# A change to a kernel

A Trainium2 kernel in Tile for eight cores. Each change is traced through the code before it is run; then its result is given, and at the end why.

## The inputs

From the reference program:

~~~python
kernel_name = 'mk_macaron_d1_jaxref_r8_90a7e0'
_drawn_inputs = setup_float32
def setup_float32(seed: int=0):
    np.random.seed(seed)
    _w = jnp.asarray
    def _L0_attn_setup():
        import jax, jax.numpy as jnp
        import numpy as np
        N_HEAD = 16
        EPS = 1e-05
        ROPE_BASE = 10000.0
        key = jax.random.key(0)
        ks = jax.random.split(key, 6)
        B, T, C = (2, 256, 128)
        s = 0.02
        return {'x': jax.random.normal(ks[0], (B, T, C), dtype=jnp.float32), 'wq': jax.random.normal(ks[1], (C, C), dtype=jnp.float32) * s, 'wk': jax.random.normal(ks[2], (C, C), dtype=jnp.float32) * s, 'wv': jax.random.normal(ks[3], (C, C), dtype=jnp.float32) * s, 'wproj': jax.random.normal(ks[4], (C, C), dtype=jnp.float32) * s, 'g_rms': jnp.ones((C // N_HEAD,), dtype=jnp.float32)}
    _L0_attn_in = _L0_attn_setup()
    def _L0_ffn_setup():
        import jax, jax.numpy as jnp
        import numpy as np
        D_MODEL, D_FF, N_EXP = (128, 512, 8)
        key = jax.random.key(0)
        ks = jax.random.split(key, 8)
        s = lambda fan_in: 1.0 / np.sqrt(fan_in)
        x = jax.random.normal(ks[0], (4, 256, D_MODEL), dtype=jnp.float32)
        Wr = jax.random.uniform(ks[1], (N_EXP, D_MODEL), jnp.float32, -s(D_MODEL), s(D_MODEL))
        br = jax.random.uniform(ks[2], (N_EXP,), jnp.float32, -s(D_MODEL), s(D_MODEL))
        W1 = jax.random.uniform(ks[3], (N_EXP, D_FF, D_MODEL), jnp.float32, -s(D_MODEL), s(D_MODEL))
        b1 = jax.random.uniform(ks[4], (N_EXP, D_FF), jnp.float32, -s(D_MODEL), s(D_MODEL))
        W2 = jax.random.uniform(ks[5], (N_EXP, D_MODEL, D_FF), jnp.float32, -s(D_FF), s(D_FF))
        b2 = jax.random.uniform(ks[6], (N_EXP, D_MODEL), jnp.float32, -s(D_FF), s(D_FF))
        return {'x': x, 'Wr': Wr, 'br': br, 'W1': W1, 'b1': b1, 'W2': W2, 'b2': b2}
    _L0_ffn_in = _L0_ffn_setup()
    _d = {'L0_attn_x': _L0_attn_in['x'], 'L0_attn_wq': _L0_attn_in['wq'], 'L0_attn_wk': _L0_attn_in['wk'], 'L0_attn_wv': _L0_attn_in['wv'], 'L0_attn_wproj': _L0_attn_in['wproj'], 'L0_attn_g_rms': _L0_attn_in['g_rms'], 'L0_ffn_Wr': _L0_ffn_in['Wr'], 'L0_ffn_br': _L0_ffn_in['br'], 'L0_ffn_W1': _L0_ffn_in['W1'], 'L0_ffn_b1': _L0_ffn_in['b1'], 'L0_ffn_W2': _L0_ffn_in['W2'], 'L0_ffn_b2': _L0_ffn_in['b2']}
    _x0 = _d['L0_attn_x']
    _d['L0_attn_x'] = jax.random.normal(jax.random.fold_in(jax.random.key(0), 1), (16, 256, 128), dtype=_x0.dtype)
    del _x0
    return _d
def setup_float32(seed=0):
    import zlib
    import numpy as np
    out = dict(_drawn_inputs(seed))
    spreads = {'L0_attn_g_rms': (1.0, 0.6)}
    factors = {'L0_attn_wq': 6.196, 'L0_attn_wk': 8.0, 'L0_attn_wv': 5.443, 'L0_attn_wproj': 5.307}
    for name, (base, spread) in spreads.items():
        noise = np.random.default_rng([zlib.crc32(name.encode()), seed]).standard_normal(out[name].shape)
        drawn = base * np.exp(spread * noise) if base else spread * noise
        out[name] = jnp.asarray(drawn.astype(out[name].dtype))
    for name, factor in factors.items():
        out[name] = (out[name] * factor).astype(out[name].dtype)
    return out
def setup_inputs():
    return {k: jnp.asarray(v).astype(jnp.bfloat16) for k, v in setup_float32(0).items()}
~~~

## The kernel

This version passes the check below.

~~~python
import numpy as np
import ml_dtypes
import concourse.bass as bass
from concourse import mybir
F32 = mybir.dt.float32
BF16 = mybir.dt.bfloat16
F16 = mybir.dt.float16
OP = mybir.AluOpType
AF = mybir.ActivationFunctionType
AX = mybir.AxisListType
EPS = 1e-5
C1, C2 = 80, 96
G2MAX = 27.0
SH = 0.25
RSQ8 = float(1.0 / np.sqrt(8.0))
def input_shard_spec():
    m = ("core_a", "core_b", "hbm")
    return {"L0_attn_x": (m, None, None), "L0_ffn_W1": (m, None, None), "L0_ffn_W2": (m, None, None),
            "L0_ffn_b1": (m, None)}
def _tables():
    p = np.arange(128)
    inv = (1.0 / 10000.0 ** (np.arange(0, 8, 2, dtype=np.float32) / np.float32(8))).astype(np.float32)
    pos = (2 * p[:, None] + np.arange(2)[None, :]).astype(np.float32)
    fr = (pos[:, :, None] * inv).astype(np.float32)
    cos, sin = np.cos(fr), np.sin(fr)
    ct = np.concatenate([cos, cos], -1).reshape(128, 16)
    st = np.concatenate([sin, -sin], -1).reshape(128, 16)
    row0 = np.zeros((128, 128)); row0[0] = 1
    ce = np.zeros((128, 64)); ce[0, 0:32] = np.tile(C1 * np.arange(8), 4); ce[0, 32:64] = np.tile(C2 * np.arange(8), 4)
    cbf = np.concatenate([np.eye(128), p[:, None] < p[None, :], np.ones((128, 128)), row0, ce, ct, st], 1)
    hm = np.stack([((p // 8) % 4 == i) for i in range(4)], 1)
    return np.concatenate([cbf, hm], 1).astype(ml_dtypes.bfloat16)
def kernel(tc, ins, outs):
    nc = tc.nc
    cbf_np = _tables()
    NB = cbf_np.shape[1]
    cbf_d = nc.inline_tensor(cbf_np, name="cbf")
    V, S, P, T, G = nc.vector, nc.scalar, nc.sync, nc.tensor, nc.gpsimd
    GRP = [list(range(8))]
    with tc.tile_pool(name="sb", bufs=1) as sb, tc.tile_pool(name="wk", bufs=1) as wk, \
            tc.tile_pool(name="ps", bufs=1, space=bass.MemoryType.PSUM) as psp:
        uid = [0]
        def pst(b, dt=F32, nb=1):
            uid[0] += 1
            return psp.tile([128, nb * (512 if dt == F32 else 1024)], dt, name="pb%d_%d" % (b, uid[0]), offset=b * 2048)
        def copy(eng, out, in_):
            (S.copy if eng is S else eng.tensor_copy)(out, in_)
        x_in = ins["L0_attn_x"]
        xb = sb.tile([128, 4, 128], BF16, name="xb")
        cb = sb.tile([128, NB], BF16, name="cb")
        slotc = sb.tile([128, 16], F32, name="slotc")
        hm = sb.tile([128, 4], F32, name="hm")
        ident32 = sb.tile([128, 128], F32, name="ident32")
        iota = sb.tile([128, 8 * C2], F16, name="iota")
        wr = sb.tile([8, 128], BF16, name="wr")
        brb = sb.tile([128, 8], BF16, name="brb")
        gb = sb.tile([128, 8], BF16, name="gb")
        w1 = sb.tile([128, 4, 128], BF16, name="w1")
        w2 = sb.tile([128, 512], BF16, name="w2")
        b1c = sb.tile([128, 4], BF16, name="b1c")
        b2b = sb.tile([128, 1024], BF16, name="b2b")
        wqkv = sb.tile([128, 4, 128], BF16, name="wqkv")
        S.preload_act_table_set("natural_log_exp_and_others")
        P.dma_start(out=w1[:], in_=ins["L0_ffn_W1"][0, :, :].rearrange("(p c) d -> p c d", c=4))
        P.dma_start(out=b1c[:], in_=ins["L0_ffn_b1"][0, :].rearrange("(p c) -> p c", c=4))
        P.dma_start(out=cb[:], in_=cbf_d[:, :])
        P.dma_start(out=xb[:].rearrange("p (s j) d -> p s (j d)", s=2), in_=x_in[:, :, :].rearrange("s (p j) d -> p s (j d)", j=2))
        P.dma_start(out=wr[:], in_=ins["L0_ffn_Wr"][:, :])
        P.dma_start(out=w2[:], in_=ins["L0_ffn_W2"][0, :, :])
        P.dma_start(out=brb[:], in_=ins["L0_ffn_br"][:].partition_broadcast(128))
        P.dma_start(out=b2b[0:C2, :], in_=ins["L0_ffn_b2"][:, :].rearrange("e f -> (e f)").partition_broadcast(C2))
        for k, nm in enumerate(("wq", "wk", "wv", "wproj")):
            P.dma_start(out=wqkv[:, k, :], in_=ins["L0_attn_" + nm][:, :])
        P.dma_start(out=gb[:], in_=ins["L0_attn_g_rms"][:].partition_broadcast(128))
        ident, tri, ones, row0 = cb[:, 0:128], cb[:, 128:256], cb[:, 256:384], cb[:, 384:512]
        ce, ct, st = cb[:, 512:576], cb[:, 576:592], cb[:, 592:608]
        for k, c in enumerate((C1, C2)):
            G.iota(slotc[:, 8 * k:8 * k + 8], [[c, 8]], base=0, channel_multiplier=1, allow_small_or_imprecise_dtypes=True)
        G.iota(iota[:], [[1, 8 * C2]], base=0, channel_multiplier=0, allow_small_or_imprecise_dtypes=True)
        epst = sb.tile([128, 1], F32, name="epst")
        V.memset(epst[:], EPS)
        mhalf = sb.tile([128, 1], F32, name="mhalf")
        V.memset(mhalf[:], -0.5)
        I32 = mybir.dt.int32
        cnt = sb.tile([128, 4, 8], F32, name="cnt")
        cap = sb.tile([128, 4, 8], F32, name="cap")
        bad = sb.tile([128, 44], F32, name="bad")
        bsum = sb.tile([128, 4], F32, name="bsum")
        badm = sb.tile([16, 1], F32, name="badm")
        bade = sb.tile([16, 8, 1], F32, name="bade")
        badi = sb.tile([16, 1], I32, name="badi")
        G.memset(cap[:, 0:2, :], float(C1))
        G.memset(cap[:, 2:4, :], float(C2))
        def check_g():
            G.tensor_tensor(bad[:, 36:44], gb[:], gb[:], OP.mult)
            G.tensor_scalar(bad[:, 36:44], bad[:, 36:44], G2MAX, None, OP.is_gt)
        def check_routes():
            V.tensor_tensor(bad[:, 0:32], cnt[:].rearrange("p r e -> p (r e)"), cap[:].rearrange("p r e -> p (r e)"), OP.is_gt)
            V.tensor_reduce(bsum[:], cnt[:], AX.X, OP.add)
            V.tensor_scalar(bad[:, 32:36], bsum[:], 256.0, None, OP.not_equal)
            V.tensor_reduce(badm[:], bad[0:16, :], AX.X, OP.max)
        vaug = [sb.tile([128, 2, 16, 9], BF16, name="vaug%d" % s) for s in range(2)]
        for s in range(2):
            G.memset(vaug[s][:], 1.0)
        G.tensor_copy(hm[:], cb[:, 608:612])
        G.tensor_copy(ident32[:], ident)
        wrT = sb.tile([128, 8], F32, name="wrT")
        wrTb = sb.tile([128, 8], BF16, name="wrTb")
        wrc = sb.tile([128, 8], F32, name="wrc")
        wrhi = sb.tile([128, 8], BF16, name="wrhi")
        wrlo = sb.tile([128, 8], BF16, name="wrlo")
        def prep_router():
            t = pst(2, BF16)
            T.transpose(t[:, 0:8], wr[:], ident[0:8, 0:8])
            S.copy(wrTb[:], t[:, 0:8])
            S.copy(wrT[:], t[:, 0:8])
            yield
            t = pst(6)
            T.matmul(t[:, 0:8], ones, wrTb[:], start=True, stop=True)
            yield
            V.scalar_tensor_tensor(wrc[:], t[:, 0:8], -1.0 / 128, wrT[:], OP.mult, OP.add)
            yield
            V.tensor_copy(wrhi[:], wrc[:])
            yield
            V.tensor_tensor(wrlo[:], wrc[:], wrhi[:], OP.subtract)
            yield
        w1T = sb.tile([128, 8, 512], BF16, name="w1T")
        w2T = sb.tile([128, 8, 512], BF16, name="w2T")
        w1m = sb.tile([128, 512], BF16, name="w1m")
        w2m = sb.tile([128, 512], BF16, name="w2m")
        w1f = sb.tile([128, 4, 128], BF16, name="w1f")
        rs = sb.tile([128, 4], F32, name="rs")
        ident2 = sb.tile([128, 128], BF16, name="ident2")
        b1k = sb.tile([128, 4], F32, name="b1k")
        junk = sb.tile([128, 128], BF16, name="junk")
        def prep_w1a():
            V.tensor_reduce(rs[:, 0:2], w1[:, 0:2, :], AX.X, OP.add)
            V.tensor_scalar(b1k[:], b1c[:], 1.0 / (128 * SH), None, OP.mult)
            for c in (2, 3):
                S.activation(junk[:], w1[:, c, :], AF.Copy, scale=-1.0 / 128, accum_out=rs[:, c:c + 1])
            V.scalar_tensor_tensor(rs[:, 0:2], rs[:, 0:2], -1.0 / 128, b1k[:, 0:2], OP.mult, OP.add)
            V.tensor_tensor(rs[:, 2:4], rs[:, 2:4], b1k[:, 2:4], OP.add)
            for c in range(4):
                if c < 2:
                    V.tensor_scalar(w1f[:, c, :], w1[:, c, :], rs[:, c:c + 1], None, OP.add)
                else:
                    S.activation(w1f[:, c, :], w1[:, c, :], AF.Identity, bias=rs[:, c:c + 1])
        def prep_w2():
            t = pst(7, BF16)
            w2v = w2[:].rearrange("d (p c) -> d c p", c=4)
            for c in range(4):
                T.transpose(t[:, c * 128:(c + 1) * 128], w2v[:, c, :], ident)
            S.copy(w2m[:], t[:, 0:512])
        def prep_w1b():
            t = [pst(3, BF16), pst(4, BF16)]
            for c in range(4):
                T.transpose(t[c // 2][:, (c % 2) * 128:(c % 2 + 1) * 128], w1f[:, c, :], ident)
            V.tensor_copy(w1m[:, 0:256], t[0][:, 0:256])
            S.copy(w1m[:, 256:512], t[1][:, 0:256])
        def send_w():
            with tc.collective(replica_groups=GRP, shared_outs=[w1T[:], w2T[:]], sems=2) as cc:
                sa, sb_ = cc.sems
                cc.remote_dma_broadcast_einops(w1T[:], w1m[:], remote_sem=sa, repeat="R p f -> S p R f")
                cc.remote_dma_broadcast_einops(w2T[:], w2m[:], remote_sem=sb_, repeat="R p f -> S p R f")
                cc.wait_inc(sa, 16, acquire=[w1T[:]])
                cc.wait_inc(sb_, 16, acquire=[w2T[:]])
        wT = sb.tile([128, 4, 128], BF16, name="wT")
        wall = sb.tile([128, 640], BF16, name="wall")
        gct = sb.tile([128, 2, 8], BF16, name="gct")
        gst = sb.tile([128, 2, 8], BF16, name="gst")
        gsw = sb.tile([128, 8], BF16, name="gsw")
        wphi = sb.tile([128, 8], BF16, name="wphi")
        wplo = sb.tile([128, 8], BF16, name="wplo")
        def prep_attn():
            t = pst(3, BF16)
            for k in range(4):
                T.transpose(t[:, k * 128:(k + 1) * 128], wqkv[:, k, :], ident)
            V.tensor_copy(wT[:].rearrange("p k d -> p (k d)"), t[:, 0:512])
            yield
            t = pst(0)
            wv = wT[:].rearrange("p k d -> p (k d)")
            T.matmul(t[:, 0:384], ones, wv[:, 0:384], start=True, stop=True)
            T.matmul(t[:, 384:392], wqkv[:, 3, :], wrhi[:], start=True, stop=False)
            T.matmul(t[:, 384:392], wqkv[:, 3, :], wrlo[:], start=False, stop=True)
            V.scalar_tensor_tensor(wall[:, 0:256], t[:, 0:256], -1.0 / 128, wv[:, 0:256], OP.mult, OP.add)
            V.scalar_tensor_tensor(wall[:, 512:640], t[:, 256:384], -1.0 / 128, wv[:, 256:384], OP.mult, OP.add)
            V.tensor_copy(wphi[:], t[:, 384:392])
            V.tensor_tensor(wplo[:], t[:, 384:392], wphi[:], OP.subtract)
            wv_ = wall[:, 0:256].rearrange("p (h a b) -> p h a b", a=2, b=4)
            ws_ = wall[:, 256:512].rearrange("p (h a b) -> p h a b", a=2, b=4)
            for a in range(2):
                G.tensor_copy(ws_[:, :, a, :], wv_[:, :, 1 - a, :])
            check_g()
            G.tensor_copy(gsw[:, 0:4], gb[:, 4:8])
            G.tensor_copy(gsw[:, 4:8], gb[:, 0:4])
            G.tensor_tensor(gct[:], ct.rearrange("p (j k) -> p j k", j=2), gb[:].unsqueeze(1).to_broadcast([128, 2, 8]), OP.mult)
            G.tensor_tensor(gst[:], st.rearrange("p (j k) -> p j k", j=2), gsw[:].unsqueeze(1).to_broadcast([128, 2, 8]), OP.mult)
            yield
        def warm(n):
            d = pst(4)
            for _ in range(n):
                T.matmul(d[:], ident, cb[:, 0:512], start=True, stop=True)
        def wt(s, shape, dt, name, bufs=1):
            return wk.tile(shape, dt, name=name + str(s), tag=name + str(s), bufs=bufs)
        def bnstats(s, X, n):
            mv = wt(s, [128, n, 2], F32, "mv")
            st6 = wt(s, [128, n, 6], F32, "st6")
            for i in range(n):
                V.bn_stats(st6[:, i, :], X[:, i, :])
            for i in range(n):
                V.bn_aggr(mv[:, i, :], st6[:, i, :])
            return mv
        def route(seqs, X, first, bk, out, C, f, xeng=None, dge=None, dbe=S, xpe=V, pool=False):
            s0, n = seqs[0], 2 * len(seqs)
            lnv = wt(s0, [128, n], F32, "lnv")
            rstd = wt(s0, [128, n], F32, "rstd")
            std = wt(s0, [128, n], F32, "std")
            mv = wt(s0, [128, n, 2], F32, "mv")
            st6 = wt(s0, [128, n, 6], F32, "st6")
            for i in range(n):
                V.bn_stats(st6[:, i, :], X[:, i, :])
                if first:
                    yield
            for i in range(n):
                V.bn_aggr(mv[:, i, :], st6[:, i, :])
            def rsd():
                S.activation(lnv[:], mv[:, :, 1], AF.Ln, bias=epst[:])
                S.activation(std[:], lnv[:], AF.Exp, scale=0.5)
                S.activation(rstd[:], lnv[:], AF.Exp, scale=-0.5)
            bias = wt(s0, [128, n, 8], F32, "lbias")
            if first:
                XT = wt(s0, [128, n * 128], BF16, "XT16")
                t = pst(bk[0], BF16)
                t2 = pst(bk[1], BF16)
                for i in range(n):
                    T.transpose((t if i < 2 else t2)[:, (i % 2) * 128:(i % 2 + 1) * 128], X[:, i, :], ident)
                S.copy(XT[:, 0:256], t[:, 0:256])
                V.tensor_copy(XT[:, 256:512], t2[:, 0:256])
                yield
                rsd()
                yield
                lgp = pst(bk[2])
                for i in range(n):
                    xt_i = XT[:, i * 128:(i + 1) * 128]
                    T.matmul(lgp[:, i * 8:i * 8 + 8], xt_i, wrhi[:], start=True, stop=False)
                    T.matmul(lgp[:, i * 8:i * 8 + 8], xt_i, wrlo[:], start=False, stop=True)
                V.tensor_tensor(bias[:], std[:].unsqueeze(2).to_broadcast([128, n, 8]), brb[:].unsqueeze(1).to_broadcast([128, n, 8]), OP.mult)
            else:
                yield
                lgp = lgy[s0]
                if pool:
                    ve = rsqrt_pool(s0, mv[:, :, 1], rstd[:])
                    yield
                    V.tensor_tensor(std[:], ve[:], rstd[:], OP.mult)
                else:
                    rsd()
                for i in range(n):
                    V.scalar_tensor_tensor(bias[:, i, :], brb[:], std[:, i:i + 1], lgx[s0][:, i, :], OP.mult, OP.add)
            nsh = wt(s0, [128, n], F32, "nsh")
            xh = wt(s0, [128, n, 128], BF16, "xh")
            lg = wt(s0, [128, n, 8], F32, "lg")
            V.tensor_tensor(lg[:], lgp[:, 0:8 * n].rearrange("p (i e) -> p i e", e=8), bias[:], OP.add)
            mx = wt(s0, [128, n], F32, "mx")
            V.tensor_reduce(mx[:], lg[:], AX.X, OP.max)
            oh = wt(s0, [128, n, 8], BF16, "oh")
            V.tensor_tensor(oh[:], lg[:], mx[:].unsqueeze(2).to_broadcast([128, n, 8]), OP.is_equal)
            V.scalar_tensor_tensor(nsh[:], std[:], -SH, mv[:, :, 0], OP.mult, OP.add)
            if first:
                V.scalar_tensor_tensor(nsh[:], nsh[:], -1.0, rstd[:], OP.mult, OP.mult)
                for i in range(n):
                    S.activation(xh[:, i, :], X[:, i, :], AF.Identity, bias=nsh[:, i:i + 1], scale=rstd[:, i:i + 1])
            else:
                for i in range(n):
                    xeng.tensor_scalar(xh[:, i, :], X[:, i, :], nsh[:, i:i + 1], rstd[:, i:i + 1], OP.subtract, OP.mult)
            yield
            rk = pst(bk[1] if first else bk[2])
            r = rk[:, 0:8 * n]
            T.matmul(r, row0, ce[:, 32 * f:32 * f + 8 * n], start=True, stop=False, skip_group_check=True)
            T.matmul(r, tri, oh[:].rearrange("p i e -> p (i e)"), start=False, stop=False, skip_group_check=True)
            for k in range(n // 2):
                T.matmul(rk[:, 16 * k + 8:16 * k + 16], ones, oh[:, 2 * k, :], start=False, stop=True, skip_group_check=True)
            for k in range(n // 2):
                for i in range(2):
                    T.matmul(lgp[:, 64 + 8 * k:72 + 8 * k], ones, oh[:, 2 * k + i, :], start=(i == 0), stop=(i == 1), skip_group_check=True)
            dm = wt(s0, [128, n, 8], F32, "dm")
            V.tensor_tensor(dm[:], r.rearrange("p (i e) -> p i e", e=8), oh[:], OP.mult)
            dest = wt(s0, [128, n], F32, "dest")
            V.tensor_reduce(dest[:], dm[:], AX.X, OP.add)
            V.tensor_copy(cnt[:, 2 * f + s0:2 * f + s0 + n // 2, :], lgp[:, 64:64 + 4 * n].rearrange("p (k e) -> p k e", e=8))
            yield
            Pm, dg = {}, {}
            for k, s in enumerate(seqs):
                Pm[s] = wt(s, [128, 2, 8 * C2], BF16, "Pm")[:, :, 0:8 * C]
                for i in range(2):
                    V.tensor_scalar(Pm[s][:, i, :], iota[:, 0:8 * C], dest[:, 2 * k + i:2 * k + i + 1], None, OP.is_equal)
                out[s] = (wt(s, [128, 8 * C2], BF16, "xps"), wt(s, [128, 256], F16, "db"))
                if not first:
                    yield
                    dg[s] = dest_diag(s, dest[:, 2 * k:2 * k + 2], dge)
            if first:
                for k, s in enumerate(seqs):
                    dg[s] = dest_diag(s, dest[:, 2 * k:2 * k + 2], V if k == 0 else G)
            yield
            for k, s in enumerate(seqs):
                xp = [pst(bk[3 * k])[:, 0:4 * C], pst(bk[3 * k + 1])[:, 0:4 * C]]
                def gather(h, i):
                    T.matmul(xp[h], xh[:, 2 * k + i, :], Pm[s][:, i, h * 4 * C:(h + 1) * 4 * C], start=(i == 0), stop=(i == 1))
                dbp = pst(bk[3 * k + 2])
                def columns():
                    T.matmul(dbp[:, 0:256], ones, dg[s][:].rearrange("p i t -> p (i t)"), start=True, stop=True)
                if first:
                    for i in range(2):
                        for h in range(2):
                            gather(h, i)
                    columns()
                    copy(S, out[s][0][:, 0:4 * C], xp[0])
                    copy(xpe if k == 0 else S, out[s][0][:, 4 * C:8 * C], xp[1])
                    copy(dbe if k == 0 else V, out[s][1][:], dbp[:, 0:256])
                else:
                    gather(0, 0)
                    gather(0, 1)
                    copy(S, out[s][0][:, 0:4 * C], xp[0])
                    yield
                    gather(1, 0)
                    gather(1, 1)
                    copy(xpe, out[s][0][:, 4 * C:8 * C], xp[1])
                    yield
                    columns()
                    copy(dbe, out[s][1][:], dbp[:, 0:256])
                yield
        def dest_diag(s, d2, eng):
            dg = wt(s, [128, 2, 128], F16, "dg")
            for i in range(2):
                eng.tensor_scalar(dg[:, i, :], ident, d2[:, i:i + 1], None, OP.mult)
            return dg
        def unperm(s, db, C, f, gset=(3, 7), per=3):
            pt_ = wt(s, [C2, 8, 256], BF16, "PT")
            PT[s] = pt_
            order = [e for e in range(8) if e in gset] + [e for e in range(8) if e not in gset]
            for n, e in enumerate(order):
                (G if e in gset else V).tensor_scalar(pt_[0:C, e, :], db[0:C, :], slotc[0:C, 8 * f + e:8 * f + e + 1], None, OP.is_equal)
                if n >= len(gset) and (n - len(gset)) % per == per - 1:
                    yield
            yield
        rt, qk, yv, PT, xb1, lgx, lgy = {}, {}, {}, {}, {}, {}, {}
        class Experts:
            def __init__(self, s, xps, hb, yb, ub, C, X=None):
                self.s, self.xps, self.hb, self.yb, self.C, self.X = s, xps, hb, yb, C, X
                self.un, self.hT, self.ysb, self.n = pst(ub), {}, {}, 0
                self.out = self.un[:, 0:256]
            def H(self, es, eng):
                C = self.C
                for e in es:
                    hp = pst(self.hb[e % len(self.hb)])
                    for c in range(4):
                        T.matmul(hp[:, c * C:(c + 1) * C], w1T[:, e, c * 128:(c + 1) * 128], self.xps[:, e * C:(e + 1) * C], start=True, stop=True)
                    hT = wt(self.s, [128, 4 * C2], BF16, "hT", 8)[:, 0:4 * C]
                    if eng is S:
                        S.activation(hT, hp[:, 0:4 * C], AF.Relu)
                    else:
                        V.tensor_scalar(hT, hp[:, 0:4 * C], 0.0, None, OP.max)
                    self.hT[e] = hT
            def Y(self, ep, eng):
                C = self.C
                yp = pst(self.yb[ep % len(self.yb)])
                bias = eng is S
                if bias:
                    T.matmul(yp[0:C, 0:256], row0[0:C2, 0:C], b2b[0:C2, ep * 256:(ep + 1) * 256], start=True, stop=False, skip_group_check=True)
                for k in range(2):
                    e = 2 * ep + k
                    for c in range(4):
                        T.matmul(yp[0:C, k * 128:(k + 1) * 128], self.hT[e][:, c * C:(c + 1) * C], w2T[:, e, c * 128:(c + 1) * 128],
                                 start=(c == 0 and not bias), stop=(c == 3), skip_group_check=True)
                ysb = wt(self.s, [C2, 256], BF16, "ysb", 4)[0:C]
                if bias:
                    S.copy(ysb, yp[0:C, 0:256])
                else:
                    V.tensor_tensor(ysb, yp[0:C, 0:256], b2b[0:C, ep * 256:(ep + 1) * 256], OP.add)
                self.ysb[ep] = ysb
            def R(self):
                for i in range(2):
                    T.matmul(self.un[:, i * 128:(i + 1) * 128], ident2[:], self.X[:, i, :], start=(i == 0), stop=False, skip_group_check=True)
                self.n = 1
            def U(self, ep):
                for i in range(2):
                    for k in range(2):
                        e = 2 * ep + k
                        T.matmul(self.un[:, i * 128:(i + 1) * 128], PT[self.s][0:self.C, e, i * 128:(i + 1) * 128], self.ysb[ep][:, k * 128:(k + 1) * 128],
                                 start=(self.n == 0), stop=(ep == 3 and k == 1 and i == 1), skip_group_check=True)
                        self.n += 1
        fl = lambda a: a.rearrange("p i d -> p (i d)")
        def rsqrt_pool(s, var, out):
            ve = wt(s, [128, 2], F32, "ve")
            V.tensor_scalar(ve[:], var, EPS, None, OP.add)
            G.tensor_tensor(out, ve[:], mhalf[:].to_broadcast([128, 2]), OP.pow)
            return ve
        def attn_prep(s, un, x1, tb, qb, vb, ttb, res, lean):
            x1b = wt(s, [128, 2, 128], BF16, "x1b")
            S.activation(fl(x1b[:]), un, AF.Copy, scale=0.5)
            if not lean:
                V.tensor_scalar(fl(x1[:]), un, 0.5, None, OP.mult)
            yield
            t = pst(tb, BF16)
            for i in range(2):
                T.transpose(t[:, i * 128:(i + 1) * 128], x1b[:, i, :], ident)
            xT = wt(s, [128, 256], BF16, "xT")
            copy(V if lean else S, xT[:], t[:, 0:256])
            xb1[s] = (x1b, xT)
            yield
            if lean:
                V.tensor_scalar(fl(x1[:]), un, 0.5, None, OP.mult)
            qk_, sw_ = pst(qb), pst(qb + 1)
            vp = pst(vb)
            mv = bnstats(s, x1, 2)
            epv = wt(s, [128, 2], F32, "epv")
            V.tensor_scalar(epv[:], mv[:, :, 1], EPS, EPS * EPS, OP.mult, OP.add)
            rstd = wt(s, [128, 2], F32, "rstd")
            if lean:
                rsqrt_pool(s, mv[:, :, 1], rstd[:])
            hv = lambda a: a.rearrange("p (h d) -> p h d", d=8)
            hv2 = lambda a: a.rearrange("p (j h d) -> p j h d", j=2, d=8)
            tb3 = lambda a: a.unsqueeze(2).to_broadcast([128, 2, 32, 8])
            sq = wt(s, [128, 512], BF16, "sq")
            m1 = wt(s, [128, 2, 32, 8], BF16, "m1")
            m2 = wt(s, [128, 2, 32, 8], BF16, "m2")
            for i in range(2):
                T.matmul(qk_[:, i * 256:(i + 1) * 256], xT[:, i * 128:(i + 1) * 128], wall[:, 0:256], start=True, stop=True)
            if lean:
                V.tensor_copy(m1[:].rearrange("p j h d -> p (j h d)"), qk_[:])
                V.tensor_tensor(sq[:], m1[:].rearrange("p j h d -> p (j h d)"), m1[:].rearrange("p j h d -> p (j h d)"), OP.mult)
                m3 = wt(s, [128, 2, 32, 8], BF16, "m3")
                G.tensor_tensor(m3[:], m1[:], tb3(gct[:]), OP.mult)
                m1 = m3
                yield
            else:
                S.activation(sq[:], qk_[:], AF.Square)
            for i in range(2):
                T.matmul(sw_[:, i * 256:(i + 1) * 256], xT[:, i * 128:(i + 1) * 128], wall[:, 256:512], start=True, stop=True)
            V.tensor_tensor(m2[:], hv2(sw_[:]), tb3(gst[:]), OP.mult)
            if lean:
                yield
            for i in range(2):
                T.matmul(vp[:, i * 128:(i + 1) * 128], xT[:, i * 128:(i + 1) * 128], wall[:, 512:640], start=True, stop=True)
            ss = wt(s, [128, 2, 32], F32, "ss")
            V.tensor_reduce(ss[:], hv2(sq[:]), AX.X, OP.add)
            rinv = wt(s, [128, 2, 32], F32, "rinv")
            if lean:
                for i in range(2):
                    V.tensor_scalar(ss[:, i, :], ss[:, i, :], 0.125, epv[:, i:i + 1], OP.mult, OP.add)
            yield
            if lean:
                S.activation(rinv[:], ss[:], AF.Ln)
            else:
                for i in range(2):
                    S.activation(rinv[:, i, :], ss[:, i, :], AF.Ln, bias=epv[:, i:i + 1], scale=0.125)
            S.activation(rinv[:], rinv[:], AF.Exp, scale=-0.5)
            if not lean:
                V.tensor_tensor(m1[:], hv2(qk_[:]), tb3(gct[:]), OP.mult)
            V.tensor_tensor(m1[:], m1[:], m2[:], OP.add)
            qr = wt(s, [128, 2, 256], BF16, "qr")
            V.tensor_tensor(qr[:].rearrange("p j (h d) -> p j h d", d=8), m1[:], rinv[:].unsqueeze(3).to_broadcast([128, 2, 32, 8]), OP.mult)
            if not lean:
                lnv = wt(s, [128, 2], F32, "lnv")
                S.activation(lnv[:], mv[:, :, 1], AF.Ln, bias=epst[:])
                S.activation(rstd[:], lnv[:], AF.Exp, scale=-0.5)
            yield
            tt = [pst(b, BF16) for b in ttb]
            for k in (1, 0):
                for i in range(2):
                    T.transpose(tt[k][:, i * 128:(i + 1) * 128], qr[:, i, k * 128:(k + 1) * 128], ident)
            qT = wt(s, [128, 256], BF16, "qT")
            kT = wt(s, [128, 4, 256], BF16, "kT")
            if not lean:
                S.copy(qT[:], tt[0][:, 0:256])
            res[s] = (qT, kT)
            kr = wt(s, [128, 256], BF16, "kr")
            V.tensor_copy(kr[:], tt[1][:, 0:256])
            if lean:
                V.tensor_copy(qT[:], tt[0][:, 0:256])
            for v in range(4):
                (V if lean or v < 2 else G).tensor_scalar(kT[:, v, :], kr[:], hm[:, v:v + 1], None, OP.mult)
            for i in range(2):
                V.tensor_scalar(vaug[s][:, i, :, 0:8], hv(vp[:, i * 128:(i + 1) * 128]), rstd[:, i:i + 1], None, OP.mult)
            yield
        def logits_x1(s, x1, tbk, mbk, eng):
            x1b, xT = xb1[s]
            xl = wt(s, [128, 2, 128], BF16, "xl")
            G.tensor_tensor(fl(xl[:]), fl(x1[:]), fl(x1b[:]), OP.subtract)
            yield
            t = pst(tbk, BF16)
            for i in range(2):
                T.transpose(t[:, i * 128:(i + 1) * 128], xl[:, i, :], ident)
            xlT = wt(s, [128, 256], BF16, "xlT")
            copy(eng, xlT[:], t[:, 0:256])
            yield
            m = pst(mbk)
            for i in range(2):
                c = slice(i * 128, (i + 1) * 128)
                o_ = m[:, 8 * i:8 * i + 8]
                T.matmul(o_, xT[:, c], wrhi[:], start=True, stop=False)
                T.matmul(o_, xT[:, c], wrlo[:], start=False, stop=False)
                T.matmul(o_, xlT[:, c], wrhi[:], start=False, stop=True)
            lgx[s] = wt(s, [128, 2, 8], F32, "lgx")
            V.tensor_copy(lgx[s][:].rearrange("p i e -> p (i e)"), m[:, 0:16])
            yield
        def attn_core(s, qT, kT, cbk, ub, res):
            yp = pst(ub)
            ypv = yp[:, 0:288].rearrange("p (j h d) -> p j h d", j=2, d=9)
            res[s] = ypv
            pts = {}
            def scores(p):
                v, rp = p // 2, p % 2
                sc = pst(cbk[p % 2], nb=2)
                for js in range(2):
                    for q in range(2):
                        r = 2 * rp + q
                        T.matmul(sc[:, q * 512 + js * 256:q * 512 + (js + 1) * 256],
                                 kT[32 * r:32 * r + 32, v, js * 128:(js + 1) * 128], qT[32 * r:32 * r + 32, :],
                                 start=True, stop=True, tile_position=(32 * r, 0))
                pt = wt(s, [128, 2, 2, 2, 128], BF16, "pt", 3)
                S.activation(pt[:].rearrange("p a b c d -> p (a b c d)"), sc[:], AF.Exp, scale=RSQ8)
                pts[p] = pt
            def pv(p):
                v, rp = p // 2, p % 2
                for q in range(2):
                    h = (2 * rp + q) * 4 + v
                    for jt in range(2):
                        for js in range(2):
                            T.matmul(ypv[:, jt, h, :], pts[p][:, q, js, jt, :], vaug[s][:, js, h, :], start=(js == 0), stop=(js == 1))
            return scores, pv
        def attn_out(s, ypv, x1, x2, tb, pb):
            rec = wt(s, [128, 2, 16], F32, "rec")
            V.reciprocal(rec[:], ypv[:, :, :, 8])
            yn = wt(s, [128, 2, 128], BF16, "yn")
            V.tensor_tensor(yn[:].rearrange("p j (h d) -> p j h d", d=8), ypv[:, :, :, 0:8], rec[:].unsqueeze(3).to_broadcast([128, 2, 16, 8]), OP.mult)
            yield
            t = pst(tb, BF16)
            for j in range(2):
                T.transpose(t[:, j * 128:(j + 1) * 128], yn[:, j, :], ident)
            yield
            yT = wt(s, [128, 256], BF16, "yT")
            V.tensor_copy(yT[:], t[:, 0:256])
            pr = pst(pb)
            for j in range(2):
                T.matmul(pr[:, j * 128:(j + 1) * 128], yT[:, j * 128:(j + 1) * 128], wT[:, 3, :], start=True, stop=True)
            lgy[s] = pst(tb)
            for j in range(2):
                T.matmul(lgy[s][:, 8 * j:8 * j + 8], yT[:, j * 128:(j + 1) * 128], wphi[:], start=True, stop=False)
                T.matmul(lgy[s][:, 8 * j:8 * j + 8], yT[:, j * 128:(j + 1) * 128], wplo[:], start=False, stop=True)
            yield
            V.tensor_tensor(x2[:], pr[:, 0:256].rearrange("p (j d) -> p j d", j=2), x1[:], OP.add)
            yield
        x1 = [sb.tile([128, 2, 128], F32, name="x1%d" % s) for s in range(2)]
        x2 = [sb.tile([128, 2, 128], F32, name="x2%d" % s) for s in range(2)]
        xs = [xb[:, 2 * s:2 * s + 2, :] for s in range(2)]
        every = [sb.tile([128, 8, 256], BF16, name="every%d" % s) for s in range(2)]
        again = [sb.tile([128, 8, 256], BF16, name="again%d" % s) for s in range(2)]
        mine = [sb.tile([128, 256], BF16, name="mine%d" % s) for s in range(2)]
        o = outs[0]
        ov = o[:, :, :].rearrange("(r s) (p j) d -> s p r (j d)", s=2, j=2)
        def send_flags():
            with tc.collective(replica_groups=GRP, shared_outs=[bade[:]], sems=1) as cc:
                (sem,) = cc.sems
                cc.remote_dma_broadcast_einops(bade[:], badm[:], remote_sem=sem, repeat="R p f -> S p R f")
                cc.wait_inc(sem, 16, acquire=[bade[:]])
        def send(s, every):
            halves = [slice(0, 64), slice(64, 128)]
            with tc.collective(replica_groups=GRP, shared_outs=[every[:]], sems=2) as cc:
                for q, sem in zip(halves, cc.sems):
                    cc.remote_dma_broadcast_einops(every[q], mine[s][q], remote_sem=sem, repeat="R p f -> S p R f")
                for q, sem in zip(halves, cc.sems):
                    cc.wait_inc(sem, 16, acquire=[every[q]])
            for q in halves:
                P.dma_start(out=ov[s, q], in_=every[q])
        def run(g, n=1):
            for _ in range(n):
                if next(g, 0) == 0:
                    return False
            return True
        def drain(g):
            while run(g):
                pass
        def fin(s, g):
            V.scalar_tensor_tensor(mine[s][:], g, 0.5, fl(x2[s][:]), OP.mult, OP.add)
        ET = mybir.EngineType
        with tc.manual_schedule(engines={ET.PE, ET.DVE, ET.Activation}):
            prep_w1a()
            S.activation(ident2[:], ident, AF.Copy, scale=2.0)
            pr = prep_router()
            r = route([0, 1], xb, True, (0, 1, 2, 5, 6, 7), rt, C1, 0)
            run(pr)
            run(r)
            prep_w1b()
            run(pr)
            run(r)
            run(pr)
            run(r)
            run(pr)
            run(r)
            run(pr)
            run(r)
            run(r)
            prep_w2()
            send_w()
            run(r)
            warm(2)
            run(r)
            warm(1)
            w = prep_attn()
            run(r)
            run(r)
            e0 = Experts(0, rt[0][0], (0, 1, 2), (2, 3), 4, C1, xs[0])
            e1 = Experts(1, rt[1][0], (5, 6), (3, 6), 7, C1, xs[1])
            u0 = unperm(0, rt[0][1], C1, 0)
            u1 = unperm(1, rt[1][1], C1, 0, (1, 3, 5, 7), 2)
            e0.H((0, 1, 2, 3, 4, 5), S)
            drain(u0)
            run(r)
            e0.R()
            e0.H((6, 7), S)
            run(w)
            e0.Y(0, V)
            e1.H((0, 1), S)
            e0.Y(1, V)
            run(w)
            e0.U(0)
            e1.H((2,), S)
            e0.Y(2, V)
            e0.U(1)
            e1.H((3,), S)
            e0.Y(3, V)
            e0.U(2)
            e1.H((4,), S)
            run(u1)
            e0.U(3)
            a0 = attn_prep(0, e0.out, x1[0], 2, 0, 4, (2, 5), qk, False)
            run(a0)
            e1.H((5,), S)
            e1.R()
            run(a0)
            run(u1)
            e1.H((6, 7), S)
            run(a0)
            l0 = logits_x1(0, x1[0], 1, 5, S)
            run(l0)
            e1.Y(0, S)
            run(a0)
            e1.Y(1, S)
            e1.U(0)
            e1.Y(2, S)
            e1.U(1)
            e1.Y(3, S)
            run(a0)
            run(l0)
            e1.U(2)
            e1.U(3)
        with tc.manual_schedule(engines={ET.PE, ET.DVE, ET.Activation}):
            s0, v0 = attn_core(0, *qk[0], (2, 0), 4, yv)
            a1 = attn_prep(1, e1.out, x1[1], 6, 5, 7, (5, 6), qk, True)
            run(a1)
            s0(0)
            run(l0)
            run(a1)
            s0(1)
            run(a1)
            s0(2)
            v0(0)
            run(a1)
            s0(3)
            v0(1)
            run(a1)
            s0(4)
            v0(2)
            run(a1)
            s0(5)
            v0(3)
            s0(6)
            v0(4)
            drain(a1)
            s0(7)
            v0(5)
            s1, v1 = attn_core(1, *qk[1], (2, 5), 7, yv)
            s1(0)
            v0(6)
            v0(7)
            o0 = attn_out(0, yv[0], x1[0], x2[0], 0, 1)
            run(o0)
            l1 = logits_x1(1, x1[1], 1, 1, V)
            run(l1)
            s1(1)
            s1(2)
            run(o0)
            v1(0)
            s1(3)
            run(o0)
            v1(1)
            drain(o0)
            r0 = route([0], x2[0], False, (0, 1, 4), rt, C2, 1, V, V, V, S, True)
            run(r0, 2)
            s1(4)
            v1(2)
            run(l1)
            s1(5)
            run(l1)
            run(r0)
            v1(3)
            s1(6)
            v1(4)
            s1(7)
            run(r0)
            v1(5)
            v1(6)
            run(r0)
            v1(7)
            o1 = attn_out(1, yv[1], x1[1], x2[1], 5, 6)
            run(o1)
            run(r0, 2)
            run(o1)
            run(r0)
            run(o1)
            e0 = Experts(0, rt[0][0], (0, 1), (2, 3), 4, C2)
            e0.H((0, 1), S)
            run(o1)
            r1 = route([1], x2[1], False, (5, 6, 7), rt, C2, 1, G, V, V, V)
            run(r1)
            run(r0)
            run(r1)
            u0 = unperm(0, rt[0][1], C2, 1, (3, 5, 7), 2)
            e0.H((2, 3), S)
            e0.Y(0, S)
            e0.H((4, 5), S)
            run(r1)
            run(u0)
            e0.Y(1, S)
            e0.H((6, 7), S)
            run(r1)
            run(u0)
            e0.U(0)
            run(r1, 2)
            run(r1)
            run(u0)
            run(r1)
            e0.Y(2, S)
            e0.U(1)
            e1 = Experts(1, rt[1][0], (0, 1, 5, 6), (2, 3), 7, C2)
            u1 = unperm(1, rt[1][1], C2, 1, (3, 5, 6, 7), 2)
            e1.H((0, 1), S)
            e0.Y(3, S)
            e1.H((2, 3), V)
            e0.U(2)
            e1.H((4,), S)
            e0.U(3)
            e1.H((5,), S)
            check_routes()
            e1.Y(0, V)
            fin(0, e0.out)
            run(u1)
            e1.Y(1, V)
            e1.H((6, 7), S)
            run(u1)
            e1.U(0)
            e1.Y(2, V)
            e1.U(1)
            e1.Y(3, V)
            e1.U(2)
            e1.U(3)
            fin(1, e1.out)
        send_flags()
        send(0, every[0])
        send(1, every[1])
        V.tensor_reduce(badi[:], bade[:].rearrange("p r f -> p (r f)"), AX.X, OP.max)
        anybad = nc.values_load(badi[0:1, 0:1], min_val=0, max_val=1)
        sl = lambda shape, dt, name: wk.tile(shape, dt, name="slow_" + name, tag="slow_" + name)
        def ffn_exact(X):
            mv, st6 = sl([128, 2, 2], F32, "mv"), sl([128, 2, 6], F32, "st6")
            lnv, std, rstd, nsh = (sl([128, 2], F32, k) for k in ("lnv", "std", "rstd", "nsh"))
            xh, xhT, XT = sl([128, 2, 128], BF16, "xh"), sl([128, 256], BF16, "xhT"), sl([128, 256], F32, "XT")
            lg, w8, sel = sl([128, 2, 8], F32, "lg"), sl([128, 8], F32, "w8"), sl([128, 2, 8], F32, "sel")
            mx, acc, un = sl([128, 2], F32, "mx"), sl([128, 2, 128], F32, "acc"), sl([128, 256], F32, "un")
            for i in range(2):
                V.bn_stats(st6[:, i, :], X[:, i, :])
                V.bn_aggr(mv[:, i, :], st6[:, i, :])
            S.activation(lnv[:], mv[:, :, 1], AF.Ln, bias=epst[:])
            S.activation(std[:], lnv[:], AF.Exp, scale=0.5)
            S.activation(rstd[:], lnv[:], AF.Exp, scale=-0.5)
            V.scalar_tensor_tensor(nsh[:], std[:], -SH, mv[:, :, 0], OP.mult, OP.add)
            t, t32, lgp = pst(0, BF16), pst(1), pst(2)
            for i in range(2):
                V.tensor_scalar(xh[:, i, :], X[:, i, :], nsh[:, i:i + 1], rstd[:, i:i + 1], OP.subtract, OP.mult)
                T.transpose(t[:, i * 128:(i + 1) * 128], xh[:, i, :], ident)
                T.transpose(t32[:, i * 128:(i + 1) * 128], X[:, i, :], ident32[:])
            S.copy(xhT[:], t[:, 0:256])
            V.tensor_copy(XT[:], t32[:, 0:256])
            for i in range(2):
                T.matmul(lgp[:, 8 * i:8 * i + 8], XT[:, i * 128:(i + 1) * 128], wrc[:], start=True, stop=True)
            V.tensor_tensor(lg[:], std[:].unsqueeze(2).to_broadcast([128, 2, 8]), brb[:].unsqueeze(1).to_broadcast([128, 2, 8]), OP.mult)
            V.tensor_tensor(lg[:], lgp[:, 0:16].rearrange("p (i e) -> p i e", e=8), lg[:], OP.add)
            V.tensor_scalar(w8[:], iota[:, 0:8], -1.0, 8.0, OP.mult, OP.add)
            V.tensor_reduce(mx[:], lg[:], AX.X, OP.max)
            V.tensor_tensor(sel[:], lg[:], mx[:].unsqueeze(2).to_broadcast([128, 2, 8]), OP.is_equal)
            V.tensor_tensor(lg[:], sel[:], w8[:].unsqueeze(1).to_broadcast([128, 2, 8]), OP.mult)
            V.tensor_reduce(mx[:], lg[:], AX.X, OP.max)
            V.tensor_tensor(sel[:], lg[:], mx[:].unsqueeze(2).to_broadcast([128, 2, 8]), OP.is_equal)
            V.memset(acc[:], 0.0)
            for e in range(8):
                hp, yp = [pst(2), pst(3)], pst(4 + e % 2)
                hT = sl([128, 4, 256], BF16, "hT")
                for c in range(4):
                    T.matmul(hp[c // 2][:, (c % 2) * 256:(c % 2 + 1) * 256], w1T[:, e, c * 128:(c + 1) * 128], xhT[:], start=True, stop=True)
                for k in range(2):
                    S.activation(hT[:, 2 * k:2 * k + 2, :].rearrange("p c t -> p (c t)"), hp[k][:], AF.Relu)
                for i in range(2):
                    y = yp[:, i * 128:(i + 1) * 128]
                    T.matmul(y, row0[0:C2, :], b2b[0:C2, e * 128:(e + 1) * 128], start=True, stop=False, skip_group_check=True)
                    for c in range(4):
                        T.matmul(y, hT[:, c, i * 128:(i + 1) * 128], w2T[:, e, c * 128:(c + 1) * 128], start=False, stop=(c == 3), skip_group_check=True)
                    V.scalar_tensor_tensor(acc[:, i, :], y, sel[:, i, e:e + 1], acc[:, i, :], OP.mult, OP.add)
            V.scalar_tensor_tensor(un[:], fl(X[:]), 2.0, fl(acc[:]), OP.mult, OP.add)
            return un
        def attn_exact(s, un):
            drain(attn_prep(s, un[:], x1[s], 2, 0, 4, (2, 3), qk, False))
            qT, kT = qk[s]
            yp = pst(7)
            ypv = yp[:, 0:288].rearrange("p (j h d) -> p j h d", j=2, d=9)
            for h in range(16):
                r, v = h // 4, h % 4
                for j in range(2):
                    sc, tp = pst(2 * j), pst(2 * j + 1, BF16)
                    mx, pe, pT = sl([128, 1], F32, "smx"), sl([128, 256], BF16, "pe"), sl([128, 256], BF16, "pT")
                    T.matmul(sc[:, 0:256], qT[32 * r:32 * r + 32, j * 128:(j + 1) * 128], kT[32 * r:32 * r + 32, v, :],
                             start=True, stop=True, tile_position=(32 * r, 0))
                    V.tensor_reduce(mx[:], sc[:, 0:256], AX.X, OP.max)
                    V.tensor_scalar(mx[:], mx[:], -RSQ8, None, OP.mult)
                    S.activation(pe[:], sc[:, 0:256], AF.Exp, scale=RSQ8, bias=mx[:])
                    for js in range(2):
                        T.transpose(tp[:, js * 128:(js + 1) * 128], pe[:, js * 128:(js + 1) * 128], ident)
                    V.tensor_copy(pT[:], tp[:, 0:256])
                    for js in range(2):
                        T.matmul(ypv[:, j, h, :], pT[:, js * 128:(js + 1) * 128], vaug[s][:, js, h, :], start=(js == 0), stop=(js == 1))
            drain(attn_out(s, ypv, x1[s], x2[s], 0, 1))
        with tc.If(anybad > 0, preferred_fallthrough_block=False):
            for s in range(2):
                xf = sl([128, 2, 128], F32, "xf")
                V.tensor_copy(xf[:], xs[s])
                attn_exact(s, ffn_exact(xf))
                un = ffn_exact(x2[s])
                V.tensor_scalar(mine[s][:], un[:], 0.5, None, OP.mult)
                send(s, again[s])
~~~

## The check

Each version is built for the chip and then run in the instruction-level simulator with its race detector on. The run must end, and the outputs must be finite and agree with the reference within bounds. A version can fail by a data race, a semaphore race, a deadlock, NaN or inf, wrong values, a read of memory that it has not written, or a refusal by the build. The simulator fills memory that was never written with NaN and refuses most reads of bytes that still belong to an earlier tile. Tile gives a tile its slot at its first write; tiles of one tag take their slots in the order in which the code first writes them, while other ready work may be reordered; a deadlock over slots is found when the kernel is built.

## Change 1, to the kernel above

~~~diff
--- before.py
+++ after.py
@@ -721,20 +721,19 @@
             e0 = Experts(0, rt[0][0], (0, 1), (2, 3), 4, C2)
             e0.H((0, 1), S)
             run(o1)
-            r1 = route([1], x2[1], False, (5, 6, 7), rt, C2, 1, G, V, V, V)
+            r1 = route([1], x2[1], False, (5, 6, 7), rt, C2, 1, V, V, V, V)
             run(r1)
             run(r0)
+            u0 = unperm(0, rt[0][1], C2, 1, (3, 5, 7), 2)
+            run(u0)
             run(r1)
-            u0 = unperm(0, rt[0][1], C2, 1, (3, 5, 7), 2)
             e0.H((2, 3), S)
             e0.Y(0, S)
             e0.H((4, 5), S)
             run(r1)
-            run(u0)
             e0.Y(1, S)
             e0.H((6, 7), S)
             run(r1)
-            run(u0)
             e0.U(0)
             run(r1, 2)
             run(r1)
~~~

### Trace

1. The diff, in order.
 - Hunk line 1: `r1 = route([1], x2[1], ...)` changes `xeng` from G to V, so the two `xh` instructions of sequence 1 move engine. Tag `xh1`, shape [128,2,128] BF16.
 - Hunk line 2: `u0 = unperm(0, rt[0][1], C2, 1, (3, 5, 7), 2)` moves ahead of the second `run(r1)`, with one `run(u0)` after it. Tags `PT0` and `db0`.
 - Hunk lines 3 and 4: the two `run(u0)` after the later `run(r1)` calls go. Steps of `PT0` are affected. No PSUM bank or semaphore is named.

2. `xeng` as V. The lines are `xeng.tensor_scalar(xh[:, i, :], X[:, i, :], nsh[:, i:i + 1], rstd[:, i:i + 1], OP.subtract, OP.mult)`. X is `x2[1]` in SBUF, F32; the scalars are [128,1] F32 of one dtype; the output is BF16 in SBUF. The Trainium skill's VectorE page allows two [P,1] scalars of one dtype. `nsh` is written by V just before, and `rstd` by S in `rsd()`; Tile tracks both. `xeng` is used nowhere else in `route`. Legal, and sequence 0 already gets V here.

3. Is `db0` written before the earlier `run(u0)`? Count the yields of `r0` (not first, one sequence, pool): 1 after `bn_aggr`, 2 after `rsqrt_pool`, 3 after `xh`, 4 after `cnt`, 5 before `dest_diag`, 6 after it, 7 and 8 after the gathers, 9 after `columns()` and `copy(dbe, out[s][1][:], dbp[:, 0:256])`. The calls are `run(r0, 2)` (1, 2), `run(r0)` (3), `run(r0)` (4), `run(r0)` (5), `run(r0, 2)` (6, 7), `run(r0)` (8), and the `run(r0)` after the first `run(r1)` (9). That ninth run writes `db`, and `u0` stands right after it. The V copy into `db` precedes the V comparisons, and the G ones depend on it through Tile. The data is there.

4. Does the new `PT0` tile wait on something later? Its predecessor was read by the first-layer `e0.U(0)` to `e0.U(3)`, all in the first manual block. Those precede on PE, so the slot can be freed without any instruction behind the new writes. No cycle.

5. How many steps does `u0` need? With `gset` (3,5,7) and `per` 2, `order` is [3,5,7,0,1,2,4,6]. The yield test is `n >= len(gset) and (n - len(gset)) % per == per - 1`.
 - n=0,1,2: e=3,5,7 on G; n=3: e=0, remainder 0; n=4: e=1, remainder 1, yield. First run: 3,5,7,0,1.
 - n=5: e=2; n=6: e=4, remainder 1, yield. Second run: 2,4.
 - n=7: e=6, remainder 0; then the final `yield`. Third run: 6.
 
 Three runs are needed.

6. How many runs remain? After the change there is the new `run(u0)` before the second `run(r1)`, and the surviving one after `run(r1, 2)` and `run(r1)`. The two between are removed and only one is added. The hunk header agrees: 20 lines become 19. No later `run(u0)` or `drain(u0)` stands in the second block. So two runs, and the instruction for e=6 is never emitted.

7. Who reads e=6? `e0.U(0)` takes e=0,1 after the first run. `e0.U(1)` takes 2,3 after the second. `e0.U(2)` takes 4,5, all written. `e0.U(3)` has ep=3, k=0, e=6: `PT[self.s][0:self.C, e, i * 128:(i + 1) * 128]`, C=96, so it reads `pt_[0:96, 6, 0:128]` and then 128:256. `PT[s] = pt_` names the new tile, whose e=6 column was not written.

8. What lies there? Tag `PT0` has `bufs=1`, so the second-layer tile has the slot of the first-layer one. In the first layer `pt_[0:C, e, :]` had C=80, so partitions 0 to 79 of e=6 hold the earlier tile's bytes and 80 to 95 were never written by it. Either way the read is one that the simulator refuses, before any value goes on through `fin(0, e0.out)`.

9. Does `u1` lose anything? Order [3,5,6,7,0,1,2,4], yields after n=5 and n=7; its two runs write all eight experts. Closed.

10. Weighing: the engine move and the earlier start are sound. The missing third step is certain on every schedule, and its first reader is `e0.U(3)` in the second layer. The forecast is a read of bytes of `PT0` that the tile never wrote.

Verdict before the run: it reads memory that it has not written, or goes out of bounds (chance of passing: 2 in 100).

### Result

The version read memory that it had not written, or went out of bounds.

~~~text
concourse.bass_interp.WorkerFailure: Worker process crashed during simulation: 1 (exit code 1), 2 (exit code 1), 3 (exit code 1), 4 (exit code 1), 5 (exit code 1), 6 (exit code 1), 7 (exit code 1), 8 (exit code 1)
Worker 1 raised RuntimeError: Attempt to read data for sbuf tensor PT0_1136 (id: 196) accessed memory that's potentially conflicting with
- PT0_367 (line 204, id: 90)
(The other workers' errors are in this exception's `raised`, and on stderr.)
~~~

## Trying a fix

Steps 5 to 8 found this fault: `PT0_1136` is the second-layer tile, `PT0_367` the first-layer tile whose bytes still fill expert 6. The change removes two `run(u0)` and adds one. The repair can supply a third before `e0.U(3)`; restoring one before `e0.Y(1, S)` keeps the early start.

~~~diff
--- before.py
+++ after.py
@@ -732,4 +732,5 @@
             e0.H((4, 5), S)
             run(r1)
+            run(u0)
             e0.Y(1, S)
             e0.H((6, 7), S)
~~~

The three runs now write experts 3, 5, 7, 0, 1, then 2 and 4, then 6, all before their readers in `e0.U`. The restored run stands where the passing kernel had one, and `db0` is complete by the ninth run of `r0`. No tile, bank or semaphore is added. The remaining risk is the move of `xh1` to V or the earlier first write of `PT0`, neither tested past the crash; both follow tracked dependencies, so a pass is likely. Chance of passing: 95 in 100.

The patched version passed the check.

The pass confirms that with a third `run(u0)` expert 6 is written before `e0.U(3)` reads it. The patch cures the fault and keeps `xeng` as V and the early first run; it gives up one of the two removals. A `run(u0)` just before `e0.U(3)` would also do by the code. V for `xh1` and the earlier start were not tested apart, and the patched version was not run on a chip.

## Why change 1 failed

The rule, that most reads of bytes still belonging to an earlier tile are refused, comes from the check. Before the change, three `run(u0)` calls stood ahead of `e0.U(3)`, so all eight experts were written.

A chip would be harmed: by the code, expert 6's tokens would be put back through stale first-layer bytes, and through whatever lies in partitions 80 to 95, with no refusal to show it (not run).

The trace in hindsight. The forecast was right. Steps 5 to 7 decided it, and recounted, the nine runs of `r0` in step 3 and the two runs of `u1` in step 9 hold too. The message bears out step 8 for the earlier tile's bytes: the refusal names the earlier tile under the later one. It does not tell partitions 80 to 95 apart, so it does not show that a read of those alone would be refused. The patched version keeps V as `xeng` and the early first `run(u0)`, and its pass bears out steps 2 to 4 as far as the simulator goes.

To carry over. When calls that advance a generator are moved, count its yields for the exact arguments against the calls left, and check that every write a reader needs is emitted by a call that stands before that reader.
